# A change to a kernel

A Trainium2 kernel in Tile. Each change is traced through the code before it is run; then its result is given, and at the end why.

## The inputs

From the reference program:

~~~python
kernel_name = 'mk_seq_postln_d1_jaxref_r4_6ea376'
~~~

The reference program's inputs, by name, type and shape:

~~~text
L0_attn_x: float32 [1, 4096, 256]
L0_attn_Wqkv_w: float32 [256, 256]
L0_attn_Wqkv_b: float32 [256]
L0_attn_U: float32 [16, 32]
L0_attn_Wo_w: float32 [256, 256]
L0_ffn_w1_w: float32 [1024, 256]
L0_ffn_w1_s: float32 [1024]
L0_ffn_w2_w: float32 [1024, 256]
L0_ffn_w2_s: float32 [1024]
L0_ffn_h1_w: float32 [1024, 1024]
L0_ffn_h1_s: float32 [1024]
L0_ffn_h2_w: float32 [1024, 1024]
L0_ffn_h2_s: float32 [1024]
L0_ffn_w3_w: float32 [256, 1024]
L0_ffn_w3_s: float32 [256]
~~~

## The kernel

This version passes the check below. Parts that the changes do not touch are left out, as marked.

~~~python
from contextlib import ExitStack
import concourse.bass as bass
import concourse.tile as tile
from concourse import mybir
from concourse.bass import ts
from concourse.masks import make_identity
from concourse._compat import with_exitstack
F32 = mybir.dt.float32
F32R = mybir.dt.float32r
I32 = mybir.dt.int32
BF16 = mybir.dt.bfloat16
AF = mybir.ActivationFunctionType
ALU = mybir.AluOpType
AX = mybir.AxisListType
PSUM = bass.MemoryType.PSUM
P = 128
N = 4096
D = 256
H = 16
DK = D // H
HALF = DK // 2
NT = N // P
QB = 512
NQB = N // QB
NKT = N // P
DH = 1024
NC = DH // P
BT = 4
VROW = H * (DK + 1) + 16
ROUND = 12582912.0
LN_EPS = 1e-5
@with_exitstack
def attn_ffn_kernel(
    ctx: ExitStack,
    tc: tile.TileContext,
    x: bass.AP,
    wqkvT: bass.AP,
    bqkv: bass.AP,
    uT: bass.AP,
    woT: bass.AP,
    w1T: bass.AP,
    s1: bass.AP,
    w2T: bass.AP,
    s2: bass.AP,
    h1T: bass.AP,
    hs1: bass.AP,
    h2T: bass.AP,
    hs2: bass.AP,
    w3T: bass.AP,
    s3: bass.AP,
    s3row: bass.AP,
    bias2: bass.AP,
    csq: bass.AP,
    csk: bass.AP,
    blockmask: bass.AP,
    out: bass.AP,
):
    nc = tc.nc
    x_t = x.rearrange("(t p) d -> p t d", p=P)
    out_t = out.rearrange("(t p) d -> p t d", p=P)
    const = ctx.enter_context(tc.tile_pool(name="const", bufs=1))
    stat = ctx.enter_context(tc.tile_pool(name="stat", bufs=4))
    ident = const.tile([P, P], F32, name="ident")
    make_identity(nc, ident)
    identb = const.tile([P, P], BF16, name="identb")
    make_identity(nc, identb)
    ones = const.tile([P, P], F32, name="ones")
    nc.gpsimd.memset(ones, 1.0)
    eps = const.tile([P, 1], F32, name="eps")
    nc.gpsimd.memset(eps, LN_EPS)
    minus_half = const.tile([P, BT], F32, name="minus_half")
    nc.gpsimd.memset(minus_half, -0.5)
    most = const.tile([P, BT, 2], F32, name="most")
    nc.gpsimd.memset(most, 1e-6)
    dram = ctx.enter_context(tc.tile_pool(name="dram", bufs=1, space=bass.MemoryType.DRAM))
    y_dram = [dram.tile([QB, D], F32, name=f"y_dram{b}") for b in range(NQB)]
    q_dram = [dram.tile([H, 2, DK, QB], F32, name=f"q_dram{b}") for b in range(NQB)]
    k_dram = [dram.tile([2, 2, DK, H, N // H], F32, name=f"k_dram{b}") for b in range(NQB)]
    ma_dram = [dram.tile([32, P], F32, name=f"ma_dram{b}") for b in range(2)]
    flag = const.tile([1, 1], I32, name="flag")
    sgn_qkv = const.tile([P, 2, D], BF16, name="sgn_qkv")
    alpha_qkv = const.tile([P, D], F32, name="alpha_qkv")
    sgn_o = const.tile([P, 2, D], BF16, name="sgn_o")
    alpha_o = const.tile([P, D], F32, name="alpha_o")
    total_o = const.tile([P, 1], F32, name="total_o")
    bias_bc = const.tile([P, D], F32, name="bias_bc")
    scales = {}
    for name, src in (("s1", s1), ("s2", s2), ("hs1", hs1), ("hs2", hs2), ("s3", s3)):
        scales[name] = const.tile([P, src.shape[1]], F32, name=f"sc_{name}")
    def magnitudes(w, wabs, bank):
        nc.scalar.activation(wabs, w, AF.Abs)
        ps = bank([P, 512], F32)
        for k in range(2):
            nc.tensor.matmul(
                ps[:, :D], lhsT=ones, rhs=wabs[:, k, :], start=(k == 0), stop=(k == 1)
            )
        return ps
    def signs(w, neg, ps, sgn, alpha):
        tot = stat.tile([P, 1], F32, name="ttot")
        nc.vector.tensor_reduce(tot, ps[:, :D], AX.X, ALU.add)
        th = stat.tile([P, 1], F32, name="tth")
        nc.vector.tensor_scalar(th, tot, 1.0 / (D * D), 0.05, ALU.mult, ALU.mult)
        nth = stat.tile([P, 1], F32, name="tnth")
        nc.vector.tensor_scalar(nth, th, -1.0, None, ALU.mult)
        nc.vector.tensor_scalar(neg, w, nth, None, ALU.is_le)
        nc.vector.scalar_tensor_tensor(sgn, w, th, neg, ALU.is_ge, ALU.subtract)
        nc.vector.tensor_scalar(alpha, ps[:, :D], 1.0 / D, None, ALU.mult)
    def quantize_steps(src, bank, eng, ma7=None):
        held = {}
        def biggest(i):
            tiles = slice(0, BT) if i is None else slice(i, i + 1)
            nc.vector.tensor_reduce(
                most[:, tiles, 0], src[:, tiles], AX.X, ALU.max, apply_absolute_value=True
            )
        def limit():
            held["ma"] = stat.tile([P, BT], F32, name="ma")
            nc.vector.tensor_reduce(held["ma"], most, AX.X, ALU.max)
        def sevenths():
            held["ma7"] = stat.tile([P, BT], F32, name="ma7") if ma7 is None else ma7
            nc.scalar.activation(held["ma7"], held["ma"], AF.Copy, scale=1.0 / 7.0)
        def inverse():
            held["rec"] = stat.tile([P, BT], F32, name="rec")
            nc.vector.reciprocal(held["rec"], held["ma"])
        def integers():
            t = quantp.tile([P, BT, D], F32, name="qtmp")
            rec = held["rec"].unsqueeze(2).broadcast_to([P, BT, D])
            eng.tensor_tensor(t, src, rec, ALU.mult)
            eng.tensor_scalar(t, t, 7.0, ROUND, ALU.mult, ALU.add)
            eng.tensor_scalar(t, t, 1.0, -ROUND, ALU.mult, ALU.add)
            held["q"] = quantp.tile([P, BT, D], BF16, name="qint")
            eng.tensor_scalar(held["q"], t, 7.0, -8.0, ALU.min, ALU.max)
        def transposed():
            pt = bank([P, 2, BT, P], BF16)
            for k in range(2):
                for i in range(BT):
                    nc.tensor.transpose(pt[:, k, i, :], held["q"][:, i, ts(k, P)], identb)
            held["qT"] = quantp.tile([P, 2, BT, P], BF16, name="qT")
            nc.scalar.copy(held["qT"], pt)
        return held, biggest, (limit, sevenths, inverse), integers, transposed
    def project(held, sgn, bank, i0, evacuate):
        ps = bank([P, 512], F32)
        for i in range(i0, i0 + 2):
            for k in range(2):
                nc.tensor.matmul(
                    ps[:, ts(i - i0, D)],
                    lhsT=held["qT"][:, k, i, :],
                    rhs=sgn[:, k, :],
                    start=(k == 0),
                    stop=(k == 1),
                )
        for i in range(i0, i0 + 2):
            evacuate(i, ps[:, ts(i - i0, D)], held["ma7"][:, i : i + 1])
    kpool = ctx.enter_context(tc.tile_pool(name="kpool", bufs=2))
    kprep = ctx.enter_context(tc.tile_pool(name="kprep", bufs=1))
    wpool = ctx.enter_context(tc.tile_pool(name="wpool", bufs=1))
    xpool = ctx.enter_context(tc.tile_pool(name="xpool", bufs=1))
    quantp = ctx.enter_context(tc.tile_pool(name="quantC", bufs=1))
    w1_sb = wpool.tile([P, 2, DH], F32R, name="w1_sb")
    def load_weights(sb, src, k0):
        n = min(sb.shape[1], 2)
        for k in range(0, sb.shape[1], n):
            nc.gpsimd.dma_start(
                out=sb[:, k : k + n, :],
                in_=src[(k0 + k) * P : (k0 + k + n) * P, :].rearrange("(k p) o -> p k o", p=P),
            )
    x_bufs = [xpool.tile([P, BT, D], F32, name=f"xs{i}") for i in range(3)]
    xs = {b: x_bufs[b % 3] for b in range(NT // BT)}
    def load_x(b):
        nc.sync.dma_start(out=xs[b], in_=x_t[:, ts(b, BT), :])
    def layernorm_steps(t, between=False):
        mv = stat.tile([P, BT, 2], F32, name="mv")
        sd = stat.tile([P, BT], F32, name="sd")
        inv = []
        def measure():
            for i in range(BT):
                st = stat.tile([P, 6], F32, name="st")
                nc.vector.bn_stats(st, t[:, i, :])
                nc.vector.bn_aggr(mv[:, i, :], st)
        def root():
            if not between:
                nc.scalar.activation(sd, mv[:, :, 1], AF.Sqrt, bias=eps)
                return
            nc.gpsimd.tensor_scalar(sd, mv[:, :, 1], LN_EPS, None, ALU.add)
            r = stat.tile([P, BT], F32, name="rs")
            nc.gpsimd.tensor_tensor(r, sd, minus_half, ALU.pow)
            for _ in range(2):
                e = stat.tile([P, BT], F32, name="rse")
                nc.gpsimd.tensor_tensor(e, r, r, ALU.mult)
                nc.gpsimd.tensor_tensor(e, e, sd, ALU.mult)
                nc.gpsimd.tensor_scalar(e, e, -0.5, 1.5, ALU.mult, ALU.add)
                nc.gpsimd.tensor_tensor(r, r, e, ALU.mult)
            inv.append(r)
        def scale():
            if between:
                rs = inv.pop()
            else:
                rs = stat.tile([P, BT], F32, name="rs")
                nc.vector.reciprocal(rs, sd)
            for i in range(BT):
                nc.vector.tensor_scalar(
# ... lines 201 to 203 left out
                    rs[:, i : i + 1],
                    ALU.subtract,
                    ALU.mult,
                )
        return measure, root, scale
    def front_steps(b, bank):
        xb = xs[b]
        yb = quantp.tile([P, BT, D], F32, name="yb")
        nc.sync.dma_start(out=yb, in_=y_dram[b].rearrange("(t p) d -> p t d", p=P))
        def evacuate(i, ps, ma7):
            o = quantp.tile([P, D], F32, name="o", bufs=2)
            nc.vector.scalar_tensor_tensor(o, ps, ma7, alpha_o, ALU.mult, ALU.mult)
            nc.gpsimd.tensor_tensor(xb[:, i, :], xb[:, i, :], o, ALU.add)
        held, biggest, measure_y, quantized, transposed = quantize_steps(yb, bank, nc.vector)
        def integers():
            biggest(None)
            for f in measure_y:
                f()
            quantized()
        measure, root, scale = layernorm_steps(xb, b == 0)
        return [
            integers,
            transposed,
            lambda: project(held, sgn_o, bank, 0, evacuate),
            lambda: project(held, sgn_o, bank, 2, evacuate),
            measure,
            root,
            scale,
        ]
    def parts(dst, k, g, split, eng):
        eng(dst[:, k, 0, :], g)
        if split:
            nc.vector.tensor_tensor(dst[:, k, 1, :], g, dst[:, k, 0, :].bitcast(F32), ALU.subtract)
    def transpose_x(b, k, xT, split, bank, eng):
        ps = bank([P, 512], F32)
        for i in range(BT):
            nc.tensor.transpose(ps[:, ts(i, P)], xs[b][:, i, ts(k, P)], ident)
        parts(xT, k, ps, split, eng)
    left = []
    w3_sb = wpool.tile([P, NC, D], F32R, name="w3_sb")
    xTs = {0: w3_sb.rearrange("p (k i a) d -> p k i (a d)", k=2, i=2)}
    last_unit = x_bufs[2].rearrange("p i d -> p (i d)")
    with ExitStack() as actx:
        big = actx.enter_context(tc.tile_pool(name="big", bufs=1))
        rot = actx.enter_context(tc.tile_pool(name="rot", bufs=1))
        v_all = big.tile([P, NT, VROW], F32, name="v_all")
        v_chunk = v_all[:, :, : H * (DK + 1)].rearrange("p t (c e) -> p t c e", e=DK + 1)
        ma_parts = [big.tile([P, 32], F32, name=f"ma_parts{i}") for i in range(2)]
        ma_turned = big.tile([P, 32], F32, name="ma_turned")
        cs_k = big.tile([P, 2, N // H], F32, name="cs_k")
        alpha2 = big.tile([P, 2], F32, name="alpha2")
        bias2_sb = big.tile([P, 2], F32, name="bias2")
        gmat = big.tile([P, P], F32, name="gmat")
        minus = big.tile([P, P], F32R, name="minus")
        m_parts = big.tile([P, 2, 2, 2, BT], F32R, name="m_parts")
        m_turned = big.tile([P, 32], F32, name="m_turned")
        m_rows = [big.tile([P, QB], F32R, name=f"m_rows{i}") for i in range(2)]
        y_raw = [dram.tile([QB, 4, 32], F32, name=f"y_raw{i}") for i in range(2)]
        m_dram = [dram.tile([32, P], F32, name=f"m_dram{i}") for i in range(2)]
        qpool = actx.enter_context(tc.tile_pool(name="qpool", bufs=2))
        ppool = actx.enter_context(tc.tile_pool(name="ppool", bufs=6))
        ps_sc = actx.enter_context(tc.tile_pool(name="ps_sc", bufs=2, space=PSUM))
        ps_av = actx.enter_context(tc.tile_pool(name="ps_av", bufs=1, space=PSUM))
        ps_1 = actx.enter_context(tc.tile_pool(name="ps_1", bufs=3, space=PSUM))
        def bank1(shape, dt):
            return ps_1.tile(shape, dt, name="ps1")
        def load_tables(b):
            cs = rot.tile([P, 2, QB], F32, name="cs_q")
            nc.sync.dma_start(out=cs, in_=csq[:, :, ts(b, QB)])
            return cs
        def set_up():
            nc.sync.dma_start(out=x_bufs[0], in_=x_t[:, ts(0, BT), :])
            tw, wabs, neg = (
                ppool.tile([P, 2, D], F32, name=name, tag="pr") for name in ("tw", "tabs", "tneg")
# ... lines 278 to 280 left out
            small = ppool.tile([P, 2 * QB], F32, name="small", tag="pr")
# ... lines 282 to 297 left out
            start_scales(0, held)
            nc.sync.dma_start(out=x_bufs[1], in_=x_t[:, ts(1, BT), :])
            nc.sync.dma_start(out=bias_bc, in_=bqkv.partition_broadcast(P))
            set_constants()
# ... lines 302 to 325 left out
        def output_weights():
            held = {}
            def load():
                held["w"] = quantp.tile([P, 2, 2, D], F32, name="two", tag="yb")
                nc.sync.dma_start(
                    out=held["w"][:, 0], in_=woT.rearrange("(k p) o -> p k o", p=P)
                )
            def sums():
                ps = magnitudes(held["w"][:, 0], held["w"][:, 1], bank1)
                nc.scalar.activation(
                    alpha_o, ps[:, :D], AF.Copy, scale=1.0 / D, accum_out=total_o
                )
            def steps():
                w, a = held["w"][:, 0], held["w"][:, 1]
                th = stat.tile([P, 1], F32, name="tth")
                nc.gpsimd.tensor_scalar(th, total_o, 1.0 / D, 0.05, ALU.mult, ALU.mult)
                nth = stat.tile([P, 1], F32, name="tnth")
                nc.gpsimd.tensor_scalar(nth, th, -1.0, None, ALU.mult)
                nc.gpsimd.tensor_scalar(a, w, nth, None, ALU.is_le)
                nc.gpsimd.tensor_scalar(w, w, th, None, ALU.is_ge)
                nc.gpsimd.tensor_tensor(sgn_o, w, a, ALU.subtract)
            return load, sums, steps
        pick = kpool.tile([P, N], F32R, name="kT")
# ... lines 349 to 369 left out
        def set_constants():
            nc.gpsimd.memset(minus.bitcast(F32), -1.0)
            nc.gpsimd.memset(m_parts.bitcast(F32), 0.0)
            for i in range(2):
                nc.scalar.activation(
                    m_rows[i].rearrange("p (k q) -> p k q", q=P),
                    ident.unsqueeze(1).broadcast_to([P, BT, P]),
                    AF.Copy,
                    scale=0.0,
                )
            nc.gpsimd.memset(v_chunk[:, :, :, DK : DK + 1], 1.0)
            nc.gpsimd.memset(v_all[:, :, H * (DK + 1) :], 0.0)
        def start_scales(b, held):
            nc.vector.transpose(ma_turned, ma_parts[b % 2])
            rows = ma_dram[b % 2]
            nc.sync.dma_start(out=rows.rearrange("r (b c) -> b r c", b=4), in_=ma_turned)
            held["scale"] = rot.tile([P, QB], F32, name="scale")
            nc.sync.dma_start(
                out=held["scale"],
                in_=rows[:BT].rearrange("t p -> (t p)").unsqueeze(0).broadcast_to([P, QB]),
            )
        def even_odd(b, held, o):
            if not o:
                held["eo"] = kprep.tile([P, 2, QB], F32, name="eo", tag="kr")
            x = held["eo"][:, o]
            ps = bank1([P, QB], F32)
            for k in range(2):
                nc.tensor.matmul(
                    ps,
                    lhsT=sgn_qkv[:, k, o::2],
                    rhs=held["qT"][:, k].rearrange("p t q -> p (t q)"),
                    start=(k == 0),
                    stop=(k == 1),
                )
            if b:
                nc.scalar.activation(x, ps, AF.Copy, scale=alpha2[:, o : o + 1])
                nc.gpsimd.tensor_tensor(x, x, held["scale"], ALU.mult)
                nc.gpsimd.tensor_scalar(x, x, bias2_sb[:, o : o + 1], None, ALU.add)
            else:
                nc.vector.scalar_tensor_tensor(
# ... lines 410 to 412 left out
        def two(key):
            return [rot.tile([P, 2, QB], F32, name=f"{key}{i}") for i in range(2)]
        def queries(b, held):
            t, u = two("rot")
            eng, copies = (nc.gpsimd, nc.gpsimd.tensor_copy) if b else (nc.vector, nc.scalar.copy)
            c, s = (held["cs"][:, i].unsqueeze(1).broadcast_to([P, 2, QB]) for i in range(2))
            eng.tensor_tensor(t, held["eo"], c, ALU.mult)
            eng.tensor_tensor(u, held["eo"], s, ALU.mult)
            eng.tensor_tensor(t[:, 0], t[:, 0], u[:, 1], ALU.subtract)
            eng.tensor_tensor(u[:, 0], u[:, 0], t[:, 1], ALU.add)
            q = kprep.tile([P, 4, 2, QB], F32R, name="qk", tag="kn")
            held["parts"] = q
            for h, x in enumerate((t[:, 0], u[:, 0])):
                copies(q[:, h, 0], x)
                eng.tensor_tensor(q[:, h, 1], x, q[:, h, 0].bitcast(F32), ALU.subtract)
        def store_queries(b, held):
            for h in range(2):
                for i in range(2):
                    nc.sync.dma_start(
                        out=q_dram[b][:, i, ts(h, HALF)],
                        in_=held["parts"][:, h, i].bitcast(F32),
                    )
        def rotate_keys(b, held, eng):
            if b:
                t, u = two("rot")
            else:
                t, u = (ppool.tile([P, 2, QB], F32, name="rk", tag="pr") for i in range(2))
# ... lines 440 to 443 left out
            eng.tensor_tensor(u.rearrange(by_head, j=2), eo, s, ALU.mult)
            eng.tensor_tensor(t[:, 0], t[:, 0], u[:, 1], ALU.subtract)
            eng.tensor_tensor(u[:, 0], u[:, 0], t[:, 1], ALU.add)
            held["halves"] = t[:, 0], u[:, 0]
        def regroup_keys(held):
            held["keys"] = kprep.tile([P, 2, QB], F32, name="keys", tag="krT")
            for x in range(2):
                for h in range(2):
                    nc.sync.dma_start(
                        out=held["keys"][64 * h : 64 * h + 64, x],
                        in_=held["halves"][h][64 * x : 64 * x + 64],
                    )
        def times_g(b, held, x):
            ps = bank1([P, QB], F32)
            nc.tensor.matmul(ps, lhsT=gmat, rhs=held["keys"][:, x], start=True, stop=True)
            high, low = (held["parts"][:, 2 + x, i] for i in range(2))
            nc.scalar.copy(high, ps)
            nc.vector.tensor_tensor(low, ps, high.bitcast(F32), ALU.subtract)
        def place_queries(held, qT):
            ps = bank1([P, QB], F32)
            for n in range(4):
                h, i = divmod(n, 2)
                nc.tensor.matmul(
                    ps,
                    lhsT=pick_q[:, h, i],
                    rhs=held["parts"][:, h, i],
                    start=(n == 0),
                    stop=(n == 3),
                )
            nc.scalar.copy(qT, ps)
        def place_keys(held, kT, g):
            ps = bank1([P, QB], F32)
            for k in range(2):
                x, c = divmod(2 * g + k, 8)
                for n in range(4):
                    j, i = divmod(n, 2)
                    o = 80 - 64 * j - DK * i
                    nc.tensor.matmul(
                        ps[:, ts(k, N // H)],
                        lhsT=pick_k[:, c, o : o + P],
                        rhs=held["parts"][:, 2 + x, i, ts(j, N // H)],
                        start=(n == 0),
                        stop=(n == 3),
                    )
            nc.scalar.copy(kT[:, ts(g, QB)], ps)
        def store_keys(b, held, x):
            for i in range(2):
                for j in range(2):
                    nc.sync.dma_start(
                        out=k_dram[b][j, i, :, ts(x, 8)].rearrange("e c n -> c e n"),
                        in_=held["parts"][:, 2 + x, i, ts(j, N // H)].bitcast(F32),
                    )
        def load_keys(pair, kT, j, d):
            row = 64 * j + 32 * d
            nc.sync.dma_start(
                out=kT[row : row + 32].bitcast(F32),
                in_=k_dram[pair][j].rearrange("i e c n -> (i e) (c n)"),
            )
        def load_queries(u):
            pair, qb = divmod(u, NQB)
            qTs[u] = qpool.tile([P, QB], F32R, name="qT", bufs=3)
            for j in range(2):
                for i in range(2):
                    row = 64 * j + 2 * DK * i
                    nc.sync.dma_start(
                        out=qTs[u][row : row + 2 * DK, :].bitcast(F32),
                        in_=q_dram[qb][2 * pair + j, i].unsqueeze(0).broadcast_to([2, DK, QB]),
                    )
        def natural(b, held, i0):
            def evacuate(i, ps, ma7):
                v = v_chunk[:, b * BT + i, :, :DK]
                ps, scale, bias = (
                    x.rearrange("p (c e) -> p c e", e=DK) for x in (ps, alpha_qkv, bias_bc)
                )
                nc.scalar.activation(v, ps, AF.Copy, scale=ma7)
                def rest():
                    nc.gpsimd.tensor_tensor(v, v, scale, ALU.mult)
                    nc.gpsimd.tensor_tensor(v, v, bias, ALU.add)
                held.setdefault("rest", []).append(rest)
            project(held, sgn_qkv, bank1, i0, evacuate)
        NU = (H // 2) * NQB
        LAG = NKT + 8
        AVLAG = 4
        kTs, qTs, mxs, ms, avs, probs = {}, {}, {}, {}, {}, {}
        yas, yts, y4s, ys = {}, {}, {}, {}
        todo = {}
        def at(step, f):
            todo.setdefault(step, []).append(f)
        def largest(s):
            u, i = divmod(s, NKT)
            qt, ck = divmod(i, NKT // BT) if u else divmod(i, BT)[::-1]
            if i == 0:
                mxs[u] = stat.tile([P, BT, 2, NKT // BT], F32, name="mx")
            both = ps_sc.tile([P, 2, QB], F32, name="sc") if s < LAG else None
            ps = [
                ps_1.tile([P, 512], F32, name="ps1") if both is None else both[:, j]
                for j in range(2)
            ]
            for j in range(2):
                rows = slice(64 * j, 64 * j + 64)
                nc.tensor.matmul(
                    ps[j],
                    lhsT=qTs[u][rows, ts(qt, P)],
                    rhs=kTs[u // NQB][rows, ts(ck, 512)],
                    start=True,
                    stop=True,
                )
            if both is not None:
                nc.vector.tensor_reduce(mxs[u][:, qt, :, ck], both, AX.X, ALU.max)
            else:
# ... lines 554 to 557 left out
            if i == NKT - 1:
                m = stat.tile([P, 2, BT], F32, name="m")
                nc.vector.tensor_reduce(
                    m, mxs.pop(u).rearrange("p t j c -> p j t c"), AX.X, ALU.max
                )
                ms[u] = m
        def largest_parts(u):
            parts, m = m_parts[:, 0], ms.pop(u)
            nc.scalar.copy(parts[:, :, 0, :], m)
            nc.gpsimd.tensor_tensor(
                parts[:, :, 1, :], m, parts[:, :, 0, :].bitcast(F32), ALU.subtract
            )
        def largest_rows(u):
            nc.vector.transpose(
                m_turned, m_parts.bitcast(F32).rearrange("p a j k t -> p (a j k t)")
            )
            rows = m_dram[u % 2]
            nc.sync.dma_start(out=rows.rearrange("r (b c) -> b r c", b=4), in_=m_turned)
            rows = rows[: 4 * BT].rearrange("(j k t) c -> j k (t c)", j=2, k=2)
            for j in range(2):
                nc.sync.dma_start(
                    out=m_rows[u % 2][64 * j : 64 * j + 2, :].bitcast(F32), in_=rows[j]
                )
        def weights(s):
            u, kt = divmod(s, NKT)
            ps = ps_sc.tile([P, 2, QB], F32, name="sc")
            for first in (True, False):
                for j in range(2):
                    rows = slice(64 * j, 64 * j + 64)
                    nc.tensor.matmul(
                        ps[:, j, :],
                        lhsT=minus[rows, :] if first else kTs[u // NQB][rows, ts(kt, P)],
                        rhs=m_rows[u % 2][rows, :] if first else qTs[u][rows, :],
                        start=first,
                        stop=not first,
                    )
            pr = ppool.tile([P, 2, QB], F32, name="pr")
            nc.scalar.activation(pr, ps, AF.Exp)
            probs[s] = pr
        def values(s):
            u, kt = divmod(s, NKT)
            pair = u // NQB
            if kt == 0:
                avs[u] = ps_av.tile([P, QB], F32, name="av")
# ... lines 602 to 615 left out
        def finish(u):
            if u < NU - 1:
                yas[u] = qpool.tile([P, QB], F32, name="ya", bufs=1)
            else:
                yas[u] = last_unit[:, :QB]
            nc.scalar.copy(yas[u], avs.pop(u))
            if u < NU - 1:
                yts[u] = qpool.tile([P, QB], F32, name="yt", bufs=1)
        def turn_last():
            yas[NU - 1] = last_unit[:, :QB]
            yts[NU - 1] = quantp.tile([P, BT * D], F32, name="yt", tag="qtmp")[:, :QB]
            for i in range(8):
                turn(NU - 1, i)
            gather(NU - 1)
        def turn(u, i):
            nc.vector.transpose(yts[u][:, ts(i, 64)], yas[u][:, ts(i, 64)])
        def gather(u):
            del yas[u]
            raw = y_raw[u % 2]
            yt = yts.pop(u).rearrange("p (b e) -> p b e", e=32)
            for strip in range(4):
                nc.sync.dma_start(
# ... lines 638 to 640 left out
            if u < NU - 1:
                y4s[u] = qpool.tile([P, BT, 2, 2, 32], F32, name="y4", bufs=1)
# ... lines 643 to 650 left out
        def add_strips(u):
            y4 = y4s.pop(u)
            if u < NU - 1:
                ys[u] = qpool.tile([P, BT, 2, DK + 1], F32, name="y", bufs=1)
            else:
                ys[u] = y4[:, :, :, 0, : DK + 1]
            nc.gpsimd.tensor_tensor(
                ys[u], y4[:, :, :, 0, : DK + 1], y4[:, :, :, 1, : DK + 1], ALU.add
            )
        def divide(u):
            pair, qb = divmod(u, NQB)
            y = ys.pop(u)
            den = stat.tile([P, BT, 2], F32, name="den")
            nc.vector.reciprocal(den, y[:, :, :, DK])
            yu = stat.tile([P, BT, 2, DK], F32, name="yu", bufs=2)
# ... lines 666 to 677 left out
        differ = big.tile([P, 64], F32, name="differ")
        nc.gpsimd.memset(differ, 0.0)
        chunks = [
            w[ts(k, P), :] for w, n in ((w1T, 2), (w2T, 2), (h1T, NC), (h2T, NC)) for k in range(n)
        ] + [w3T[ts(k, 4 * P), :].rearrange("(k p) o -> p k o", p=P) for k in range(NC // 4)]
        def check_weights(i):
            w = wchunks[i] = x_bufs[i % 2].rearrange("p i d -> p (i d)")
            nc.sync.dma_start(
                out=w if i < 20 else w.rearrange("p (k o) -> p k o", o=D), in_=chunks[i]
            )
            r = quantp.tile([P, DH], F32R, name="wround", tag="qtmp")
            nc.gpsimd.tensor_copy(r, w)
            nc.gpsimd.tensor_tensor(w, w, r.bitcast(F32), ALU.subtract)
        def difference(i, half):
            w = wchunks[i][:, ts(half, DH // 2)]
            nc.scalar.activation(w, w, AF.Abs, accum_out=differ[:, 2 * i + half : 2 * i + half + 1])
        def set_flag():
            d = stat.tile([P, 1], F32, name="differs")
            nc.vector.tensor_reduce(d, differ, AX.X, ALU.max)
            ps = ps_1.tile([P, 512], F32, name="ps1")
            nc.tensor.transpose(ps[:1, :P], d, ident)
            top = stat.tile([1, 1], F32, name="top")
            nc.vector.tensor_reduce(top, ps[:1, :P], AX.X, ALU.max)
            nc.vector.tensor_scalar(flag, top, 0.0, None, ALU.is_gt)
        with tc.manual_schedule():
# ... lines 703 to 714 left out
            kTs[0] = kpool.tile([P, N], F32R, name="kT")
            qTs[0] = qpool.tile([P, QB], F32R, name="qT", bufs=3)
# ... lines 717 to 738 left out
            for b in range(1, NQB):
                first = NKT * (b - 1)
                if b > 1:
# ... lines 742 to 744 left out
                    at(
                        first - 24,
                        lambda b=b: nc.sync.dma_start(out=x_bufs[b % 2], in_=x_t[:, ts(b, BT), :]),
                    )
                    for i in range(BT):
# ... lines 750 to 755 left out
                def tables(b=b, h=h):
                    start_scales(b, h)
                    h["cs"] = load_tables(b)
                t = {
                    1: (0, 3, 5, 6, 7, 21, 36, 13, 16, 29),
                    2: (9, 11, 13, 15, 16, 24, 21, 17, 20, 30),
                }.get(b, (-2, 6, 8, 10, 11, 22, 16, 12, 15, 28))
                at(first + t[0], tables)
                at(first + t[1], transposed)
# ... lines 765 to 776 left out
            def load_scales():
                for name, src in (("s1", s1), ("s2", s2), ("hs1", hs1), ("hs2", hs2), ("s3", s3)):
                    nc.sync.dma_start(out=scales[name], in_=src)
            at(NKT * NQB, load_scales)
            for u in range(NU):
                pair, qb = divmod(u, NQB)
                if qb == 2 and pair + 1 < H // 2:
                    def start_keys(pair=pair, u=u):
                        kTs[pair + 1] = kpool.tile([P, N], F32R, name="kT")
                        for i in range(4):
                            at(
                                NKT * u + 40 + 8 * i,
                                lambda i=i: load_keys(pair + 1, kTs[pair + 1], i // 2, i % 2),
                            )
# ... lines 791 to 808 left out
            last = NKT * NU
            at(last - 240, lambda: load_weights(w1_sb, w1T, 0))
            w2_sb, h1_sb, h2_sb = [None, None], [None, None], [None, None]
            def load_w2(k):
                w2_sb[k] = kprep.tile([P, 1, DH], F32R, name=f"w2_{k}", tag=("kr", "krT")[k])
                load_weights(w2_sb[k], w2T, k)
            for k in range(2):
                at(last - 230 + 10 * k, lambda k=k: load_w2(k))
            def load_h1(i):
                if i:
                    h1_sb[1] = kprep.tile([P, NC // 2, DH], F32R, name="h1b", tag="kn")
                else:
                    h1_sb[0] = kpool.tile([P, NC // 2, DH], F32R, name="h1a", tag="kT")
                load_weights(h1_sb[i], h1T, i * NC // 2)
            for i in range(2):
                at(last - 180 + 40 * i, lambda i=i: load_h1(i))
                at(last - 90, lambda i=i: load_x(i))
            def start_front():
                steps = front_steps(0, lambda shape, dt: ps_1.tile(shape, dt, name="ps1"))
                for i, f in zip((0, 6, 10, 12, 16, 18, 20), steps):
                    at(last + 2 + i, f)
                def first_xT(k):
                    transpose_x(0, k, xTs[0], True, bank1, nc.vector.tensor_copy)
                for k in range(2):
                    at(last + 28 + 2 * k, lambda k=k: first_xT(k))
            at(last - 60, start_front)
            for s in range(NKT * NU + LAG + AVLAG + 4):
                while todo.get(s):
                    todo[s].pop(0)()
                if s < NKT * NU and s % 2:
                    largest(s)
                if 0 <= s - LAG < NKT * NU:
                    weights(s - LAG)
                if s < NKT * NU and not s % 2:
                    largest(s)
    with ExitStack() as fctx:
        wpool2 = fctx.enter_context(tc.tile_pool(name="wpool2", bufs=1))
        s3_bc = wpool2.tile([P, D], F32, name="s3_bc")
        nc.sync.dma_start(out=s3_bc, in_=s3row.partition_broadcast(P))
        hpool = fctx.enter_context(tc.tile_pool(name="hpool", bufs=2))
        tmp = fctx.enter_context(tc.tile_pool(name="tmp", bufs=2))
        psum = fctx.enter_context(tc.tile_pool(name="psC", bufs=8, space=PSUM))
        h2_sb[0] = kpool.tile([P, NC // 2, DH], F32R, name="h2a", tag="kT")
        h2_sb[1] = wpool2.tile([P, NC // 2, DH], F32R, name="h2b")
        for i in range(2):
            load_weights(h2_sb[i], h2T, i * NC // 2)
        def bank(shape, dt):
            return psum.tile(shape, dt, name="ps_mm")
        def ffn(split):
            np_ = 2 if split else 1
            dt = F32R if split else F32
            nb = NT // BT
            def product(w, o, src):
                ps = bank([P, 512], F32)
                sbs, dram_w = w
                n = dram_w.shape[0] // P
                if not split:
                    wo = tmp.tile([P, NC, P], F32, name="wo", bufs=1)[:, :n, :]
                    nc.sync.dma_start(
                        out=wo, in_=dram_w[:, ts(o, P)].rearrange("(k p) o -> p k o", p=P)
                    )
                for k in range(n):
                    sb, ks = sbs[k * len(sbs) // n], k % (n // len(sbs))
                    for i in range(np_):
                        nc.tensor.matmul(
                            ps,
                            lhsT=sb[:, ks, ts(o, P)] if split else wo[:, k, :],
                            rhs=src[:, k, i, :],
                            start=(k == 0 and i == 0),
                            stop=(k == n - 1 and i == np_ - 1),
                        )
                return ps
            fTs = {}
            def next_xT(b):
                xTs[b] = tmp.tile([P, 2, np_, BT * P], dt, name="xT", bufs=1)
                for k in range(2):
                    transpose_x(b, k, xTs[b], split, bank, nc.scalar.copy)
            def gates(b, o, ha):
                pa = product(((w1_sb,), w1T), o, xTs[b])
                pb = product((w2_sb, w2T), o, xTs[b])
                gate = tmp.tile([P, BT * P], F32, name="gate", bufs=3)
                nc.scalar.activation(gate, pa, AF.Silu, scale=scales["s1"][:, o : o + 1])
                g = gate if split else ha[:, o, 0, :]
                nc.vector.scalar_tensor_tensor(
                    g, pb, scales["s2"][:, o : o + 1], gate, ALU.mult, ALU.mult
                )
                return g
            def hidden(w, sc, o, ha, hb):
                ps = product(w, o, ha)
                g = tmp.tile([P, BT * P], F32, name="gate", bufs=3) if split else hb[:, o, 0, :]
                nc.scalar.activation(g, ps, AF.Gelu, scale=scales[sc][:, o : o + 1])
                if split:
                    parts(hb, o, g, split, nc.vector.tensor_copy)
            def last_layer(b, o, ha):
                ps = product(((w3_sb,), w3T), o, ha)
                fTs[o] = tmp.tile([P, BT * P], F32, name="fT", tag="gate", bufs=3)
                nc.scalar.activation(fTs[o], ps, AF.Copy, scale=scales["s3"][:, o : o + 1])
            def add_up(b, o):
                pt = bank([P, 512], F32)
                for i in range(BT):
                    nc.tensor.transpose(pt[:, ts(i, P)], fTs[o][:, ts(i, P)], ident)
                nc.vector.tensor_tensor(
                    xs[b][:, :, ts(o, P)],
                    xs[b][:, :, ts(o, P)],
                    pt.rearrange("p (i d) -> p i d", d=P),
                    ALU.add,
                )
            def last_tokens(b, i, hb):
                ps = bank([P, 512], F32)[:, :D]
                for k in range(NC):
                    for part in range(2):
                        nc.tensor.matmul(
                            ps,
                            lhsT=hb[:, k, part, ts(i, P)],
                            rhs=w3_sb[:, k, :],
                            start=(k == 0 and part == 0),
                            stop=(k == NC - 1 and part == 1),
                        )
                f = tmp.tile([P, BT * P], F32, name="f", tag="gate", bufs=3)[:, :D]
                nc.vector.tensor_tensor(f, ps, s3_bc, ALU.mult)
                nc.vector.tensor_tensor(xs[b][:, i, :], xs[b][:, i, :], f, ALU.add)
            def end_steps(b, i):
                t = xs[b][:, i, :]
                mv = stat.tile([P, 2], F32, name="mv1")
                sd = stat.tile([P, 1], F32, name="sd1")
                st = stat.tile([P, 6], F32, name="st")
                nc.vector.bn_stats(st, t)
                nc.vector.bn_aggr(mv, st)
                nc.scalar.activation(sd, mv[:, 1:2], AF.Sqrt, bias=eps)
                def rest():
                    rs = stat.tile([P, 1], F32, name="rs1")
                    nc.vector.reciprocal(rs, sd)
                    nc.vector.tensor_scalar(t, t, mv[:, 0:1], rs, ALU.subtract, ALU.mult)
                    nc.sync.dma_start(out=out_t[:, b * BT + i, :], in_=t)
                return rest
            def store(b):
                nc.sync.dma_start(out=out_t[:, ts(b, BT), :], in_=xs[b])
            def hlayer():
                return hpool.tile([P, NC, np_, BT * P], dt, name="h")
            if not split:
                next_xT(0)
            for b in range(nb):
                fronts = ends = None
                ha = hlayer()
                g = None
                for o in range(NC + 1):
                    held, g = g, gates(b, o, ha) if o < NC else None
                    if o and split:
                        parts(ha, o - 1, held, split, nc.scalar.copy)
                    if not b and o == 1:
                        left[0]()
                    if b and o < 2:
                        add_up(b - 1, o)
                    if o == 4 and b + 1 < nb:
                        fronts = front_steps(b + 1, bank)
                if not b and split:
                    load_weights(w3_sb, w3T, 0)
                if b:
                    ends = layernorm_steps(xs[b - 1])
                hb = hlayer()
                for o in range(NC):
                    hidden((h1_sb, h1T), "hs1", o, ha, hb)
                    if o == 0 and ends:
                        ends[0]()
                    if not b and o in (2, 3):
                        left[o - 1]()
                    if fronts:
                        step = {1: 0, 4: 1, 5: 2, 6: 3, 7: 4}.get(o)
                        if step is not None:
                            fronts[step]()
                ha, hb = hb, hlayer()
                for o in range(NC):
                    hidden((h2_sb, h2T), "hs2", o, ha, hb)
                    if o == 0:
                        if fronts:
                            fronts[5]()
                        if ends:
                            ends[1]()
                        if fronts:
                            fronts[6]()
                        if ends:
                            ends[2]()
                            store(b - 1)
                    if o == 1 and b + 2 < nb:
                        load_x(b + 2)
                    if o == 3 and b + 1 < nb:
                        next_xT(b + 1)
                if split and b == nb - 1:
                    rest = None
                    for i in range(BT):
                        last_tokens(b, i, hb)
                        before, rest = rest, end_steps(b, i)
                        if before:
                            before()
                    rest()
                else:
                    for o in range(2):
                        last_layer(b, o, hb)
            if not split:
                for o in range(2):
                    add_up(nb - 1, o)
                for f in layernorm_steps(xs[nb - 1]):
                    f()
                store(nb - 1)
        differs = nc.values_load(flag[0:1, 0:1], min_val=0, max_val=1)
        with tc.If(differs == 0) as cmp:
            with tc.manual_schedule():
                ffn(True)
        with cmp.Else():
            with tc.manual_schedule():
                ffn(False)
def kernel(**inputs):
    import numpy as np
    import concourse.bacc as bacc
    from concourse.bass_utils import run_bass_kernel_spmd
    a = {k.removeprefix("L0_"): np.asarray(v) for k, v in inputs.items()}
    inv = (1.0 / np.float32(10000.0) ** (np.arange(HALF, dtype=np.float32) / np.float32(HALF)))
    ang = np.arange(N, dtype=np.float32)[:, None] * inv.astype(np.float32)
    ang = ang.astype(np.float64)
    tables = [f(ang).astype(np.float32) for f in (np.cos, np.sin)]
    same = (np.arange(P) // HALF % 8)[:, None] == np.arange(P) // DK
    def per_partition(s):
        return s.reshape(NC, P).T
    arrays = {
        "x": a["attn_x"].reshape(N, D),
        "wqkvT": a["attn_Wqkv_w"].T,
        "bqkv": a["attn_Wqkv_b"].reshape(1, D),
        "uT": a["attn_U"].T,
        "woT": a["attn_Wo_w"].T,
        "w1T": a["ffn_w1_w"].T,
        "s1": per_partition(a["ffn_w1_s"]),
        "w2T": a["ffn_w2_w"].T,
        "s2": per_partition(a["ffn_w2_s"]),
        "h1T": a["ffn_h1_w"].T,
        "hs1": per_partition(a["ffn_h1_s"]),
        "h2T": a["ffn_h2_w"].T,
        "hs2": per_partition(a["ffn_h2_s"]),
        "w3T": a["ffn_w3_w"].T,
        "s3": a["ffn_w3_s"].reshape(2, P).T,
        "s3row": a["ffn_w3_s"].reshape(1, D),
        "bias2": a["attn_Wqkv_b"].reshape(P, 2),
        "csq": np.stack([np.tile(t.T, (H, 1)) for t in tables], 1),
        "csk": np.stack(
            [t.reshape(N // H, H, HALF).transpose(1, 2, 0).reshape(P, N // H) for t in tables], 1
        ),
        "blockmask": np.where(same, np.float32(DK**-0.5), np.float32(0.0)),
    }
    nc = bacc.Bacc("TRN2", target_bir_lowering=False, num_devices=1)
    in_map, args = {}, []
    for name, v in arrays.items():
        v = np.ascontiguousarray(v)
        in_map[f"in_{name}"] = v
        args.append(
            nc.dram_tensor(f"in_{name}", v.shape, mybir.dt.from_np(v.dtype), kind="ExternalInput").ap()
        )
    o = nc.dram_tensor("out_0", (N, D), F32, kind="ExternalOutput").ap()
    with tile.TileContext(nc) as tc:
        attn_ffn_kernel(tc, *args, o)
    r = run_bass_kernel_spmd(nc, [in_map], core_ids=[0])
    return r.results[0]["out_0"].reshape(1, N, D)
~~~

## The check

Each version is built for the chip and then run in the instruction-level simulator with its race detector on. The run must end, and the outputs must be finite and agree with the reference within bounds. A version can fail by a data race, a semaphore race, a deadlock, NaN or inf, wrong values, a read of memory that it has not written, or a refusal by the build. The simulator fills memory that was never written with NaN and refuses most reads of bytes that still belong to an earlier tile. Tile gives a tile its slot at its first write; tiles of one tag take their slots in the order in which the code first writes them, while other ready work may be reordered; a deadlock over slots is found when the kernel is built.

## Change 1, to the kernel above

~~~diff
--- before.py
+++ after.py
@@ -77,6 +77,8 @@
     q_dram = [dram.tile([H, 2, DK, QB], F32, name=f"q_dram{b}") for b in range(NQB)]
     k_dram = [dram.tile([2, 2, DK, H, N // H], F32, name=f"k_dram{b}") for b in range(NQB)]
     ma_dram = [dram.tile([32, P], F32, name=f"ma_dram{b}") for b in range(2)]
+    x_dram = [dram.tile([BT * D, P], F32, name=f"x_dram{b}") for b in range(2)]
+    f_dram = [dram.tile([QB, D], F32, name=f"f_dram{b}") for b in range(2)]
     flag = const.tile([1, 1], I32, name="flag")
     sgn_qkv = const.tile([P, 2, D], BF16, name="sgn_qkv")
     alpha_qkv = const.tile([P, D], F32, name="alpha_qkv")
@@ -883,6 +885,48 @@
                 xTs[b] = tmp.tile([P, 2, np_, BT * P], dt, name="xT", bufs=1)
                 for k in range(2):
                     transpose_x(b, k, xTs[b], split, bank, nc.scalar.copy)
+            turned = {}
+            def x_blocks(b):
+                t = quantp.tile([P, BT * D], F32, name="x32", tag="qtmp")
+                x = xs[b].rearrange("p t d -> p (t d)")
+                for i in range(2):
+                    nc.vector.transpose(t[:, ts(i, 512)], x[:, ts(i, 512)])
+                for q in range(4):
+                    nc.sync.dma_start(
+                        out=x_dram[b % 2][:, ts(q, 32)].rearrange("(j r) c -> r j c", r=32),
+                        in_=t[32 * q : 32 * q + 32].rearrange("r (j c) -> r j c", c=32),
+                    )
+                turned[b] = quantp.tile([P, BT, 2, P], F32, name="xt", tag="yb")
+                nc.sync.dma_start(
+                    out=turned[b].rearrange("p t k n -> p (t k) n"),
+                    in_=x_dram[b % 2].rearrange("(j p) n -> p j n", p=P),
+                )
+            def x_parts(b):
+                x = turned.pop(b)
+                xTs[b] = tmp.tile([P, 2, np_, BT * P], dt, name="xT", bufs=1)
+                for k in range(2):
+                    high, low = (
+                        xTs[b][:, k, i].rearrange("p (t n) -> p t n", n=P) for i in range(2)
+                    )
+                    nc.scalar.copy(high, x[:, :, k])
+                    nc.vector.tensor_tensor(low, x[:, :, k], high.bitcast(F32), ALU.subtract)
+            def f_blocks(b, o):
+                t = quantp.tile([P, QB], F32, name="f32", tag=("qint", "qT")[o])
+                nc.vector.transpose(t, fTs[o])
+                for q in range(4):
+                    nc.sync.dma_start(
+                        out=f_dram[b % 2][:, o * P + 32 * q : o * P + 32 * q + 32].rearrange(
+                            "(j c) r -> c j r", c=32
+                        ),
+                        in_=t[32 * q : 32 * q + 32].rearrange("c (j r) -> c j r", r=32),
+                    )
+                if o:
+                    turned["f"] = quantp.tile([P, BT, D], F32, name="fn", tag="qtmp")
+                    nc.sync.dma_start(
+                        out=turned["f"], in_=f_dram[b % 2].rearrange("(t p) d -> p t d", p=P)
+                    )
+            def f_add(b):
+                nc.vector.tensor_tensor(xs[b], xs[b], turned.pop("f"), ALU.add)
             def gates(b, o, ha):
                 pa = product(((w1_sb,), w1T), o, xTs[b])
                 pb = product((w2_sb, w2T), o, xTs[b])
@@ -957,8 +1001,10 @@
                         parts(ha, o - 1, held, split, nc.scalar.copy)
                     if not b and o == 1:
                         left[0]()
-                    if b and o < 2:
+                    if b and o < 2 and not split:
                         add_up(b - 1, o)
+                    if b and o in (1, 2) and split:
+                        f_blocks(b - 1, o - 1)
                     if o == 4 and b + 1 < nb:
                         fronts = front_steps(b + 1, bank)
                 if not b and split:
@@ -969,17 +1015,21 @@
                 for o in range(NC):
                     hidden((h1_sb, h1T), "hs1", o, ha, hb)
                     if o == 0 and ends:
+                        if split:
+                            f_add(b - 1)
                         ends[0]()
                     if not b and o in (2, 3):
                         left[o - 1]()
                     if fronts:
-                        step = {1: 0, 4: 1, 5: 2, 6: 3, 7: 4}.get(o)
+                        step = {2: 0, 5: 1, 6: 2, 7: 3}.get(o)
                         if step is not None:
                             fronts[step]()
                 ha, hb = hb, hlayer()
                 for o in range(NC):
                     hidden((h2_sb, h2T), "hs2", o, ha, hb)
-                    if o == 0:
+                    if o == 0 and fronts:
+                        fronts[4]()
+                    if o == 1:
                         if fronts:
                             fronts[5]()
                         if ends:
@@ -989,10 +1039,15 @@
                         if ends:
                             ends[2]()
                             store(b - 1)
-                    if o == 1 and b + 2 < nb:
-                        load_x(b + 2)
-                    if o == 3 and b + 1 < nb:
+                    if o == 2:
+                        if split and b + 1 < nb:
+                            x_blocks(b + 1)
+                        if b + 2 < nb:
+                            load_x(b + 2)
+                    if o == 3 and b + 1 < nb and not split:
                         next_xT(b + 1)
+                if split and b + 1 < nb:
+                    x_parts(b + 1)
                 if split and b == nb - 1:
                     rest = None
                     for i in range(BT):
~~~

### Trace

1. The diff, hunk by hunk.
 - Allocation: adds DRAM tiles `x_dram` (2 of [1024,128]) and `f_dram` (2 of [512,256]).
 - `ffn`: adds `turned`, `x_blocks` (quantp tags `qtmp`, `yb`), `x_parts` (tmp `xT`), `f_blocks` (tags `qint`, `qT`, then `qtmp`; reads `fTs[o]`), and `f_add`.
 - Gates loop: `add_up(b - 1, o)` at o = 0, 1 stays only for the non-split branch. Split calls `f_blocks(b - 1, o - 1)` at o = 1, 2.
 - h1 loop: `f_add(b - 1)` at o = 0; front steps move from o = 1, 4, 5, 6, 7 to 2, 5, 6, 7.
 - h2 loop: `fronts[4]` at o = 0; root, scale, ends and store at o = 1; `x_blocks` and `load_x` at o = 2; `next_xT` for non-split only; `x_parts` after the loop.

2. Index map of `x_blocks`. The Trainium skill's VectorE page says a DVE transpose works on independent 32×32 blocks. So t[32q+r, 32J+c] = x[32q+c, 32J+r]. The DMA `"(j r) c -> r j c"` puts this at x_dram[32J+r, 32q+c], which is feature column by token. Row 32J+r equals 256t+128k+p, so `"(j p) n -> p j n"` gives j = 2t+k. Then turned[p,t,k,n] = x[token 128t+n, feature 128k+p]. First case J=0, q=0: right. Last case J=31, q=3: row 1023, columns 96 to 127, in bounds. Closed.

3. `x_parts`. `xTs[b][:, k, i]` is [128,512], viewed as [128,4,128]; `x[:, :, k]` is [128,4,128]. The high part is copied by ACT, the low part is subtracted by DVE, and both are SBUF operands. `np_` is 2 on split, the only caller. Every element of both k and both i is written before `gates(b + 1, 0)`. Closed.

4. Index map of `f_blocks`. fT holds [feature, token]. t[32q+c, 32J+r] = fT[32q+r, 32J+c]. The store puts it at f_dram[32J+c, 128o+32q+r], token by feature. The load `"(t p) d -> p t d"` matches the layout of xs. All 256 columns are written by o = 0 and 1 with four q each, before the o = 1 load. Closed on values.

5. Sizes of the shared tags. `qtmp`: 4·256·4 = 4096 bytes; x32 and fn are 4096. `yb`: 4096; xt is 4096. `qint`: 4·256·2 = 2048; f32 is 512·4 = 2048. `qT`: 2·4·128·2 = 2048; f32 is 2048. No slot grows.

6. Order on the single-slot quantp tags, middle trip b = 3. `f_blocks(2,0)` writes `qint`, `f_blocks(2,1)` writes `qT`, then fn takes `qtmp`. `front_steps(4)` at o = 4 loads `yb`; the earlier xt was read by `x_parts(3)` at the end of trip 2. `f_add(2)` at h1 o = 0 reads fn, before `integers` at o = 2 takes `qtmp` and `qint`. `transposed` at o = 5 takes `qT`. At h2 o = 2, x32 takes `qtmp` and xt takes `yb`, after `integers` read them. No cycle in these tags.

7. Order on xs. Scale of b+1 is at h2 o = 1, `x_blocks(b + 1)` at o = 2. `load_x(b + 2)` writes the buffer of b−1 (mod 3) after `store(b - 1)` at o = 1. `f_add(b - 1)` precedes `ends[0]`. Evacuations at o = 6, 7 precede measure at h2 o = 0. Closed by those lines. The lines filling `left` are left out, so its effect on trip 0 is not judged.

8. The tag `gate` of `tmp`. The users are `gate` in `gates`, `g` in `hidden`, and `fT` with `tag="gate", bufs=3`; three slots. The suspicion: `fTs` now lives longer, so does the rotation still have a slot? Trip b = 0 ends with `last_layer(0,0)` and `last_layer(0,1)`: slots fT0 and fT1 are live, the third is free once the last h2 `g` was consumed by `parts`.

9. Trip b = 1 in the written order. o = 0: `gates(1,0)` writes gate0 into the third slot. In split `g = gate`, so gate0 stays live until `parts(ha, 0, held, ...)` at o = 1. Before the change `add_up(0,0)` ran here and its PE transposes were the last readers of fT0. Now nothing reads fT0 at o = 0, since `if b and o in (1, 2) and split` is false.

10. o = 1: the line `held, g = g, gates(b, o, ha) if o < NC else None` runs first. Its Silu writes gate1, a fourth tile. Live are fT0 (next read by `f_blocks(0,0)`, later in this trip), fT1 (read at o = 2) and gate0 (read by `parts`, after this call). So the Silu must wait for one of three releases, all written after it.

11. Can a release get ahead? On ACT the Silu of gate1 is ahead of `nc.scalar.copy` in `parts`, so gate0 is not released while the Silu waits. On DVE the `scalar_tensor_tensor` of `gates(1,1)` needs gate1 and stands before the subtraction of gate0's low part and before `nc.vector.transpose(t, fTs[o])` of fT0. The Trainium skill's PSUM page calls the ScalarE and VectorE queues strict FIFO, so neither passes a blocked instruction. fT1's reader is later still. The cycle is: Silu(gate1) → transpose(fT0) → scalar_tensor_tensor(gate1) → Silu(gate1).

12. Could the scheduler place the fT0 transpose earlier? It is ready data-wise, and a freely reordering schedule could. But the call is `with tc.manual_schedule(): ffn(True)`, and the code hand-interleaves steps under that name, which points to written order. The printed lines do not show the builder's code for it; that is the residual doubt. Under written order the cycle is certain at b = 1, o = 1.

13. Comparison with the passing count. Before: fT0 read at o = 0, so gate1 takes its slot; fT1 read at o = 1, so gate2 has a slot. Three slots sufficed exactly. The shift from o = 0, 1 to o = 1, 2 needs a fourth slot, and `bufs=3` is unchanged. The non-split branch keeps `add_up` at o < 2 and has no such cycle.

14. Remaining places. DRAM round trips go through Tile tiles, so Tile's dependency tracking orders the reading DMAs after the writing ones. SBUF sides of the DMAs step partitions through dim 0 only, as `t[32 * q : 32 * q + 32]`. The DVE transposes read and write SBUF, F32 to F32. No race or illegal operand is found.

15. Weighing. The data maps are right and the quantp tags close. The one fault is the `gate` rotation: three live tiles when a fourth is first written, with every release queued behind it. The forecast is a slot deadlock, found when the kernel is built.

Verdict before the run: it deadlocks (chance of passing: 13 in 100).

### Result

The version deadlocked.

~~~text
DeadlockException: Deadlock detected!
Tile gate_35267 (needed by I-35268, InstActivation from kernel.py::934) is waiting for a slot of tag 'gate' (without tag= or offset=, a tile's tag is its name) of pool 'tmp' (bufs=3); all of that tag's slots are held by fT_35222, fT_35241, gate_35254.
Tile ps_mm_35335 (needed by I-35336, InstMatmult from kernel.py::875) is waiting for a slot of tag 'ps_mm' (without tag= or offset=, a tile's tag is its name) of pool 'psC' (bufs=8); all of that tag's slots are held by ps_mm_35257, ps_mm_35262, ps_mm_35278, ps_mm_35283, ps_mm_35301, ps_mm_35306, ps_mm_35316, ps_mm_35321.
If the tiles on a line above must be live at the same time, raise bufs= for their tag or give some of them another tag.
  line 1120, in kernel: with tile.TileContext(nc) as tc:
~~~

## Trying a fix

Steps 8 to 11 found it: gate_35267 is gate1 of trip b = 1, held out by fT_35222, fT_35241 and gate_35254 in `tmp` (bufs=3). The `ps_mm` line, eight banks held, is PE running into the same stall. Reading fT0 at o = 0 restores the rotation without more space.

~~~diff
--- before.py
+++ after.py
@@ -1004,6 +1004,6 @@
                     if b and o < 2 and not split:
                         add_up(b - 1, o)
-                    if b and o in (1, 2) and split:
-                        f_blocks(b - 1, o - 1)
+                    if b and o < 2 and split:
+                        f_blocks(b - 1, o)
                     if o == 4 and b + 1 < nb:
                         fronts = front_steps(b + 1, bank)
~~~

The transpose of fT0 now follows only the gate0 product on DVE and stands before anything that needs gate1, so gate1 takes fT0's slot. At o = 1 `parts` and the transpose of fT1 free two more slots for gate2 and gate3. The `qint`, `qT` and `qtmp` slots were last read in the trip before, and no byte is added. The remaining risk is a fault in the new DRAM round trips or in the left-out `left` steps, which the deadlock would have hidden. Chance of passing: 83 in 100.

The patched version passed the check.

The run confirms that reading fT0 and fT1 one step earlier removes the deadlock, and that nothing behind it fails the check; the patched version was not run on a chip. The patch cures the fault. It gives up only the one-step delay of `f_blocks`, and the DRAM route stays. A fourth `gate` slot is another place to mend, at 2048 bytes per partition, for which the printed lines do not show the room.

## Why change 1 failed

The rule that decides the case comes from the pool line and from the slot order in the build's message: with `bufs=3`, a fourth tile of tag `gate` can be written only once one of the three holders is released, and that release must not itself wait for the write. Here each release waited behind the write, as step 11 shows. Before the change, `add_up(b - 1, o)` at `o < 2` gave that release: its transposes read fT0 before the second gate tile of the trip was written, and fT1 before the third.

On a chip. The build stops while the instructions are being ordered, so no program exists and nothing reaches a chip.

The trace in hindsight. The forecast was right, and steps 8 to 11 decided it. One step is incomplete: step 8's list of the users of `gate` leaves out `f` in `last_tokens`, which has `tag="gate", bufs=3` too; it is written only in the last trip, so the count at b = 1 stands. Step 12's open doubt, whether `tc.manual_schedule()` keeps the written order, is settled as far as this failure goes: the transpose of fT0 was not placed ahead of the waiting activation. The trace did not predict the `ps_mm` line, which is likely downstream. Steps 2 to 7 and 14 closed the index maps, sizes and DRAM round trips; the patched version keeps those lines, moving only the `f_blocks` calls, and supports them. Step 7 rightly left `left` unjudged.

To carry over. When a change under `tc.manual_schedule()` moves the last read of a tile later, even by one step of a loop, recount the live tiles of its tag at each first write, including tiles of other names that share the tag. Check that some release can run without the write that needs the slot: its readers may not depend on that write, nor stand in an engine's queue behind an instruction that does.
